# Two transformer layers with split-precision attention and gated feed-forward stages

A Trainium2 kernel in raw Bass, and a series of changes to it. Each change is traced through the code, then its result is given.

The kernel runs layer-0 attention, a layer-0 gated feed-forward stage, layer-1 attention and a closing layer-1 stage, each as a block with one instruction stream per engine. Most operands are kept as a high part and a low remainder; Scalar mostly writes the high part, Vector or Pool subtracts to get the low part, and Tensor mostly sums three products of the parts in PSUM. Sync streams weights and inputs into SBUF. Layer-0 attention loops over eight key/value groups per half batch, the FFN over seven weight groups, and layer-1 attention over eight batches in four turns each. Within a block, order between engines, and between most dependent instructions of one engine, comes from counted semaphores such as `k_lo`, `w_lo` and `xn_lo`.

## The inputs

The reference program's inputs, by name, type and shape:

~~~text
x: float32 [8, 128, 512]
ctx_4096: float32 [8, 128, 512]
mask_1x1xSxS2_bk0: bool [1, 1, 128, 128]
mask_Bx1x4096_ff1: float32 [8, 1, 512]
L0_xattn_Wq: float32 [512, 4096]
L0_xattn_Wk: float32 [512, 1024]
L0_xattn_Wv: float32 [512, 1024]
L0_xattn_Wo: float32 [4096, 512]
L0_ffn_gate_t: int32 [1792, 512]
L0_ffn_up_t: int32 [1792, 512]
L0_ffn_down_t: int32 [512, 1792]
L0_ffn_gate_s: float32 [1792]
L0_ffn_up_s: float32 [1792]
L0_ffn_down_s: float32 [512]
L1_xattn_Wq: float32 [64, 128]
L1_xattn_bq: float32 [64]
L1_xattn_Wk: float32 [64, 128]
L1_xattn_bk: float32 [64]
L1_xattn_Wv: float32 [64, 128]
L1_xattn_bv: float32 [64]
L1_xattn_Wo: float32 [128, 64]
L1_xattn_bo: float32 [128]
L1_ffn_W: float32 [512, 512]
L1_ffn_bias: float32 [512]
L1_ffn_A: float32 [16, 16, 512]
L1_ffn_Bf: float32 [16, 512, 16]
L1_ffn_coeffs: float32 [16]
L1_ffn_scales: float32 [16]
~~~

## The kernel

This version passes the check below. Parts that the changes do not touch are left out, as marked.

~~~python
from contextlib import ExitStack
import concourse.bass as bass
from concourse import mybir
F32 = mybir.dt.float32
F32R = mybir.dt.float32r
F16 = mybir.dt.float16
I32 = mybir.dt.int32
U8 = mybir.dt.uint8
ALU = mybir.AluOpType
ACT = mybir.ActivationFunctionType
AX = mybir.AxisListType
P = 128
B, S, D = 8, 128, 512
KT = D // P
NH, NKV = 32, 8
G = NH // NKV
DH = 128
HB = 4
HR = HB * S
TANH_SCALE = 0.08838834764831845 / 30.0
CAP = 30.0
EPS = 1e-5
BIG = 1e30
def raw(ap):
    return ap.bitcast(F32)
def stage_semaphores(nc, ctx, prefix):
# ... lines 27 to 31 left out
    def sem(name):
        made.append(nc.alloc_semaphore(prefix + name))
        return made[-1]
    return sem
def split_passes(hi_w, lo_w, hi_x, lo_x):
    return ((hi_w, lo_x), (lo_w, hi_x), (hi_w, hi_x))
# ... lines 38 to 52 left out
def prepare(nc, io, mem):
    with ExitStack() as ctx:
        sb = lambda name, shape, dt: ctx.enter_context(nc.sbuf_tensor(name, shape, dt))
# ... lines 56 to 61 left out
        count_ps = ctx.enter_context(nc.psum_tensor("count_ps", [P, S], F32))
# ... lines 63 to 108 left out
def layer0_attention(nc, io, mem):
    RING = 4
    FILLS = 4 * (NKV + 1)
    USES = 3 + 2 * NKV
    with ExitStack() as ctx:
        sb = lambda name, shape, dt: ctx.enter_context(nc.sbuf_tensor(name, shape, dt))
        ps = lambda name, shape=[P, 512]: ctx.enter_context(nc.psum_tensor(name, shape, F32))
# ... lines 116 to 155 left out
        def once(n, per):
            return half * per + n
        def head(g, per, n):
            return half * (NKV * per) + g * per + n
# ... lines 160 to 162 left out
        def heads(eng, body):
            body(0, True, False)
            with eng.Fori(1, NKV - 1) as g:
                body(g, False, False)
            body(NKV - 1, False, True)
# ... lines 168 to 189 left out
            def body(g, first, last):
                if not last:
                    sp.wait_ge(wk_hi, head(g, 1, 1))
                    sp.wait_ge(wk_lo, head(g, 1, 1))
                    sp.dma_start(raw_k[:], wk_d[:, :, bass.ds(g * DH + DH, DH)]).then_inc(raw_k_in, 16)
                    for j in range(4):
                        piece(wq_d[:, j:j + 1, bass.ds(g * 512 + 512, 512)], j, *((in_wa, fill(0, j + 1)) if first else (in_wo, fill(g - 1, j + 1))))
                for j in range(4):
                    piece(wo_d[:, bass.ds(g * G + j, 1), :], j, *((in_wo, fill(g - 1, j + 1)) if last else (in_wa, fill(g + 1, j + 1))))
# ... lines 199 to 235 left out
        def _(act):
# ... lines 237 to 251 left out
            def v_from(c, b):
                act.wait_ge(v_mm, once(4 * c + b + 1, 8))
                nc.scalar.activation(v_all[:, b, c * 512:(c + 1) * 512], proj_ps[b % 2][:], ACT.Copy).then_inc(v_out, 1)
            def wk_split(g):
                if not (isinstance(g, int) and g == 0):
# ... lines 257 to 266 left out
            def keys_hi(g):
                act.wait_ge(k_full, head(g, 1, 1))
                if not (isinstance(g, int) and g == 0):
                    act.wait_ge(s_mm, head(g, HB, 0))
                nc.scalar.activation(kT[0][:], rope_a[:, 1, :], ACT.Copy).then_inc(k_hi, 1)
            keys_hi(0)
            def inverse_hi(g):
                act.wait_ge(inv_done, head(g, 1, 1))
                nc.scalar.activation(rinv_s[0][:], rinv[:], ACT.Copy).then_inc(inv_hi, 1)
# ... lines 276 to 278 left out
            def body(g, first, last):
# ... lines 280 to 322 left out
                def out(b):
                    act.wait_ge(o_mm, head(g, HB, b + 1))
                    if not first:
                        act.wait_ge(o_lo, head(g, HB, b + 1 - HB))
                    nc.scalar.activation(o_raw[:, b, :], out_ps[b % 2][:], ACT.Copy).then_inc(o_out, 1)
                def split_wo(j):
                    hi_of(wo, wo_hi, j, landed_wo(g, last), (v_mm, once(8, 8)) if first else (y_mm, head(g, HB, 0)))
                tanh(0)
# ... lines 331 to 336 left out
                tanh(3)
                exp(2)
                out(0)
                exp(3)
                out(1)
                split_wo(0)
                split_wo(1)
                if not last:
                    keys_hi(g + 1)
                out(2)
                split_wo(2)
                out(3)
                split_wo(3)
            heads(act, body)
            inverse_hi(NKV - 1)
            for b in range(HB):
                norm_hi(NKV - 1, b)
        @block.vector
        def _(dve):
            for b in range(HB):
                nc.vector.tensor_scalar(xn[:, b:b + 1, :], mem["x_acc"][:, bass.ds(half * HB + b, 1), :],
                                        mem["mv"][:].rearrange("p b s -> p (b s)")[:, bass.ds((half * HB + b) * 2, 1)],
                                        mem["rstd"][:, bass.ds(half * HB + b, 1)], ALU.subtract, ALU.mult).then_inc(xn_done, 1)
            for b in range(HB):
                dve.wait_ge(xn_hi, once(b + 1, HB))
                nc.vector.tensor_tensor(xnT[1][:, :, b * S:(b + 1) * S], s_ps[b % 2][:].rearrange("p (k s) -> p k s", k=KT),
                                        raw(xnT[0][:, :, b * S:(b + 1) * S]), ALU.subtract).then_inc(xn_lo, 1)
            def wk_lo_of(g):
                dve.wait_ge(wk_hi, head(g, 1, 1))
                nc.vector.tensor_tensor(wk[1][:], raw_k[:], raw(wk[0][:]), ALU.subtract).then_inc(wk_lo, 1)
            def lo_of(dst, hi, done, j, use, count):
                dve.wait_ge(ring_in[j], use)
                dve.wait_ge(hi, count)
                nc.vector.tensor_tensor(dst[1][:, j, :], ring[:, j, :], raw(dst[0][:, j, :]), ALU.subtract).then_inc(done, 1)
            for j in range(4):
                lo_of(ctxT, ctx_hi, ctx_lo, j, landed(1), once(j + 1, 4))
# ... lines 373 to 379 left out
            def reciprocal(g):
                dve.wait_ge(sum_mm, head(g, 1, 1))
                nc.vector.reciprocal(rinv[:], sum_ps[0:HB, :]).then_inc(inv_done, 1)
            def inverse_lo(g):
                dve.wait_ge(inv_hi, head(g, 1, 1))
                nc.vector.tensor_tensor(rinv_s[1][:], rinv[:], raw(rinv_s[0][:]), ALU.subtract).then_inc(inv_lo, 1)
            def rotary(slot, src, cos, sin, done):
                a = rope_a[:, slot, :].rearrange("p (b t) -> p b t", b=HB)
# ... lines 388 to 391 left out
                nc.vector.tensor_tensor(r[0:64], s[64:128], wide(sin, 0, 64), ALU.mult)
                nc.vector.tensor_tensor(r[64:128], s[0:64], wide(sin, 64, 128), ALU.mult).then_inc(done, 1)
            def cosine(h):
                nc.vector.tensor_tensor(rope_a[:, h % 2, :].rearrange("p (b t) -> p b t", b=HB),
                                        proj_ps[h % 2][:].rearrange("p (b t) -> p b t", b=HB),
                                        mem["cos_q"][:].unsqueeze(1).to_broadcast([P, HB, S]), ALU.mult).then_inc(q_mul, 1)
            def norm(g, b):
                dve.wait_ge(rinv_mm, head(g, HB, b + 1))
                dve.wait_ge(o_out, head(g, HB, b + 1))
                nc.vector.tensor_tensor(o_raw[:, b, :], o_raw[:, b, :], rinv_ps[b][:], ALU.mult).then_inc(o_norm, 1)
            def norm_lo(g, b):
                dve.wait_ge(o_hi, head(g, HB, b + 1))
                nc.vector.tensor_tensor(oT[1][:, b, :], o_raw[:, b, :], raw(oT[0][:, b, :]), ALU.subtract).then_inc(o_lo, 1)
            def add_y(g, b):
                dve.wait_ge(y_mm, head(g, HB, b + 1))
                nc.vector.tensor_tensor(mem["x_acc"][:, bass.ds(half * HB + b, 1), :], mem["x_acc"][:, bass.ds(half * HB + b, 1), :],
                                        y_ps[b % 2][:].unsqueeze(1), ALU.add).then_inc(y_add, 1)
            def keys(g):
                dve.wait_ge(k_mm, head(g, 1, 1))
                if not (isinstance(g, int) and g == 0):
                    dve.wait_ge(q_lo, head(g, G, 0))
                rotary(1, k_ps, mem["cos_k"], mem["sin_k"], k_mul)
            def keys_add(g):
                dve.wait_ge(k_mul, head(g, 1, 1))
                nc.vector.tensor_tensor(rope_a[:, 1, :], rope_a[:, 1, :], rope_b[:, 1, :], ALU.add).then_inc(k_full, 1)
            def keys_lo(g):
                dve.wait_ge(k_hi, head(g, 1, 1))
                nc.vector.tensor_tensor(kT[1][:], rope_a[:, 1, :], raw(kT[0][:]), ALU.subtract).then_inc(k_lo, 1)
            keys(0)
            keys_add(0)
            def body(g, first, last):
                def queries(h):
                    dve.wait_ge(q_mm, head(g, G, h + 1))
                    if h >= 2:
                        dve.wait_ge(q_lo, head(g, G, h - 1))
                    elif h == 1:
                        dve.wait_ge(k_lo, head(g, 1, 1))
                    cosine(h)
                def queries_lo(h):
                    dve.wait_ge(q_hi, head(g, G, h + 1))
                    nc.vector.tensor_tensor(qT[1][:, h, :], rope_a[:, h % 2, :], raw(qT[0][:, h, :]), ALU.subtract).then_inc(q_lo, 1)
                def weights_lo(b):
                    dve.wait_ge(p_hi, head(g, HB, b + 1))
                    nc.vector.tensor_tensor(pT[1][:, b % 2, :], prob[:, b % 2, :], raw(pT[0][:, b % 2, :]), ALU.subtract).then_inc(p_lo, 1)
                if not first:
                    reciprocal(g - 1)
                queries(0)
                keys_lo(g)
                if not first:
                    dve.wait_ge(o_mm, head(g, HB, 0))
                else:
                    dve.wait_ge(v_out, once(8, 8))
                nc.vector.tensor_scalar(vg[0][:], v_all[:, :, bass.ds(g * DH, DH)], 1.0, None, ALU.mult).then_inc(vg_hi, 1)
                queries(1)
                if not first:
                    inverse_lo(g - 1)
                queries_lo(0)
                queries(2)
                if not first:
                    norm(g - 1, 0)
                queries_lo(1)
                if not first:
                    norm(g - 1, 1)
                    norm_lo(g - 1, 0)
                queries(3)
                queries_lo(2)
                if not first:
                    norm(g - 1, 2)
                    norm_lo(g - 1, 1)
                    norm(g - 1, 3)
                queries_lo(3)
                if not first:
                    norm_lo(g - 1, 2)
                    add_y(g - 1, 0)
                    norm_lo(g - 1, 3)
                    add_y(g - 1, 1)
                dve.wait_ge(vg_hi, head(g, 1, 1))
                nc.vector.tensor_tensor(vg[1][:], v_all[:, :, bass.ds(g * DH, DH)], raw(vg[0][:]), ALU.subtract).then_inc(vg_lo, 1)
                if not last:
                    wk_lo_of(g + 1)
                weights_lo(0)
                weights_lo(1)
                if not first:
                    add_y(g - 1, 2)
                    add_y(g - 1, 3)
                weights_lo(2)
                weights_lo(3)
                if not last:
                    keys(g + 1)
                    keys_add(g + 1)
            heads(dve, body)
            g = NKV - 1
            reciprocal(g)
            inverse_lo(g)
            for b in range(HB):
                norm(g, b)
            for b in range(HB):
                norm_lo(g, b)
            for b in range(HB):
                add_y(g, b)
        @block.tensor
        def _(pe):
            def product(out, w, x, wsl, xsl):
                n = 0
                for k in range(KT):
                    for a, c in split_passes(w[0], w[1], x[0], x[1]):
                        last = nc.tensor.matmul(out, wsl(a, k), xsl(c, k), start=(n == 0), stop=(n == 3 * KT - 1))
                        n += 1
                return last
            for b in range(HB):
                pe.wait_ge(xn_done, once(b + 1, HB))
                if b >= 2:
                    pe.wait_ge(xn_lo, once(b - 1, HB))
                for k in range(KT):
                    last = nc.tensor.transpose(s_ps[b % 2][:, k * S:(k + 1) * S], xn[:, b, k * P:(k + 1) * P], mem["ident"][:])
                last.then_inc(xn_tr, 1)
            for c in range(2):
                pe.wait_ge((wa_hi, wo_hi)[c], once(4, FILLS))
                pe.wait_ge((wa_lo, wo_lo)[c], once(4, FILLS))
                for b in range(HB):
                    if 4 * c + b >= 2:
                        pe.wait_ge(v_out, once(4 * c + b - 1, 8))
                    product(proj_ps[b % 2][:], ctxT, (wa, wo)[c], lambda a, k: a[:, k, b * S:(b + 1) * S], lambda a, k: a[:, k, :]).then_inc(v_mm, 1)
            def y_of(g, b, first, last):
# ... lines 516 to 527 left out
                last_mm.then_inc(y_mm, 1)
            def keys(g):
                pe.wait_ge(wk_lo, head(g, 1, 1))
                if not (isinstance(g, int) and g <= 1):
                    pe.wait_ge(y_add, head(g - 1, HB, 0))
                product(k_ps[:], wk, ctxT, lambda a, k: a[:, k, :], lambda a, k: a[:, k, :]).then_inc(k_mm, 1)
# ... lines 534 to 542 left out
            keys(0)
            pe.wait_ge(xn_lo, once(HB, HB))
            def body(g, first, last):
                pe.wait_ge(wa_hi, fill(g, 4))
                pe.wait_ge(wa_lo, fill(g, 4))
                for h in range(G):
# ... lines 549 to 554 left out
                    else:
                        pe.wait_ge(v_out, once(7 + h, 8))
                    product(proj_ps[h % 2][:], wa, xnT, lambda a, k: a[:, k, h * DH:(h + 1) * DH], lambda a, k: a[:, k, :]).then_inc(q_mm, 1)
                def scores(b):
                    if b == 0:
                        pe.wait_ge(k_lo, head(g, 1, 1))
                        pe.wait_ge(q_lo, head(g, G, G))
                    if b >= 2 or not first:
                        pe.wait_ge(s_tanh, head(g, HB, b - 1))
# ... lines 564 to 567 left out
                def outputs(b):
                    pe.wait_ge(p_lo, head(g, HB, b + 1))
                    if b == 0:
                        pe.wait_ge(vg_lo, head(g, 1, 1))
                    if b == 1:
                        pe.wait_ge(q_shift, head(g, G, G))
                    elif b >= 2:
                        pe.wait_ge(o_out, head(g, HB, b - 1))
                    for n, part in enumerate((pT[1], pT[0])):
                        last = nc.tensor.matmul(sum_ps[:], mem["pick"][:, b, :], part[:, b % 2, :],
                                                start=(b == 0 and n == 0), stop=(b == HB - 1 and n == 1))
                    if b == HB - 1:
                        last.then_inc(sum_mm, 1)
                    for n, (a, c) in enumerate(split_passes(vg[0], vg[1], pT[0], pT[1])):
                        last = nc.tensor.matmul(out_ps[b % 2][:], a[:, b, :], c[:, b % 2, :], start=(n == 0), stop=(n == 2))
                    last.then_inc(o_mm, 1)
# ... lines 584 to 614 left out
        def lo(b):
            dve.wait_ge(xn_hi, b + 1)
            nc.vector.tensor_tensor(columns(xnT[1], b), bank(b), raw(columns(xnT[0], b)), ALU.subtract).then_inc(xn_lo, 1)
# ... lines 618 to 637 left out
FF = 1792
FG = 2
NG = FF // (P * FG)
def layer0_ffn(nc, io, mem):
    with ExitStack() as ctx:
        sb = lambda name, shape, dt=F32: ctx.enter_context(nc.sbuf_tensor(f"ffn_{name}", shape, dt))
        ps = lambda name: ctx.enter_context(nc.psum_tensor(f"ffn_{name}", [P, 512], F32))
        sem = stage_semaphores(nc, ctx, "ffn_")
        FW = FG * P
# ... lines 647 to 674 left out
        def _(sp):
            sp.dma_start(w_raw["gate"][:], gate_d[:, :, 0:FW]).then_inc(w_in["gate"], 16)
            sp.dma_start(w_raw["up"][:], up_d[:, :, 0:FW]).then_inc(w_in["up"], 16)
            sp.dma_start(w_raw["down"][:], down_d[:, 0:FG, :]).then_inc(w_in["down"], 16)
            sp.dma_start(scales[:], io["gu_s"].rearrange("p (i s) -> p i s", i=NG)).then_inc(scales_in, 16)
            sp.dma_start(down_s[:], io["down_s"].rearrange("(o n) -> o n", o=1).to_broadcast([P, D])).then_inc(down_s_in, 16)
            with sp.Fori(0, NG - 1) as i:
                for name, src in (("gate", gate_d[:, :, bass.ds(i * FW + FW, FW)]), ("up", up_d[:, :, bass.ds(i * FW + FW, FW)]),
# ... lines 683 to 686 left out
        def _(pool):
            pool_ln(pool)
            pool.wait_ge(xn_lo, B)
            nc.gpsimd.memset(y_acc[:], 0.0).then_inc(cleared, 1)
        @block.scalar
        def _(act):
            def split(name, i):
                act.wait_ge(w_in[name], i * 16 + 16)
                nc.scalar.activation(w[name][0][:], w_raw[name][:], ACT.Copy).then_inc(w_hi[name], 1)
# ... lines 696 to 699 left out
            def body(i, first, last):
                act.wait_ge(now_set, i + 1)
                def gate(n):
                    act.wait_ge(gu_mm, i * 4 + (n + 1))
                    if n >= 2 or not first:
                        act.wait_ge(h_full, i * 4 + (n - 1))
                    t = n % 2
                    nc.scalar.activation(silu[:, n % 2, :], gate_ps[n % 2][:], ACT.Silu, scale=now[:, t:t + 1]).then_inc(silu_done, 1)
                def hi(n):
                    r, t = n // 2, n % 2
                    act.wait_ge(h_full, i * 4 + (n + 1))
                    if not first:
                        act.wait_ge(y_mm, i * B + (HB * (r + 1) - B))
                    nc.scalar.activation(hT[0][:, t, r * HR:(r + 1) * HR], hidden[:, n % 2, :], ACT.Copy).then_inc(h_hi, 1)
                gate(0)
                gate(1)
                hi(0)
                gate(2)
                hi(1)
                gate(3)
                hi(2)
                hi(3)
                if not last:
                    act.wait_ge(gu_mm, i * 4 + 4)
                    split("gate", i + 1)
                    split("up", i + 1)
                    act.wait_ge(y_mm, i * B + B)
                    split("down", i + 1)
            groups(act, body)
        @block.vector
        def _(dve):
            def split(name, i):
                dve.wait_ge(w_hi[name], i + 1)
                nc.vector.tensor_tensor(w[name][1][:], w_raw[name][:], raw(w[name][0][:]), ALU.subtract).then_inc(w_lo[name], 1)
            vector_ln(dve)
            split("gate", 0)
# ... lines 736 to 738 left out
            def body(i, first, last):
                nc.vector.tensor_scalar(now[:].unsqueeze(1), scales[:, bass.ds(i, 1), :] if not isinstance(i, int) else scales[:, i:i + 1, :],
                                        1.0, None, ALU.mult).then_inc(now_set, 1)
                dve.wait_ge(now_set, i + 1)
                def product(n):
                    dve.wait_ge(silu_done, i * 4 + (n + 1))
                    if n >= 2 or not first:
                        dve.wait_ge(h_lo, i * 4 + (n - 1))
                    t = n % 2
                    nc.vector.scalar_tensor_tensor(hidden[:, n % 2, :], up_ps[n % 2][:], now[:, FG + t:FG + t + 1], silu[:, n % 2, :],
                                                   ALU.mult, ALU.mult).then_inc(h_full, 1)
                def lo(n):
                    r, t = n // 2, n % 2
                    dve.wait_ge(h_hi, i * 4 + (n + 1))
                    nc.vector.tensor_tensor(hT[1][:, t, r * HR:(r + 1) * HR], hidden[:, n % 2, :],
                                            raw(hT[0][:, t, r * HR:(r + 1) * HR]), ALU.subtract).then_inc(h_lo, 1)
                product(0)
                product(1)
                lo(0)
                product(2)
                lo(1)
                product(3)
                lo(2)
                lo(3)
                if first:
                    dve.wait_ge(cleared, 1)
                for b in range(B):
                    dve.wait_ge(y_mm, i * B + (b + 1))
                    nc.vector.tensor_tensor(y_acc[:, b, :], y_acc[:, b, :], y_ps[b % 2][:], ALU.add).then_inc(y_add, 1)
                    if b == 1 and not last:
                        split("gate", i + 1)
                    if b == 3 and not last:
                        split("up", i + 1)
                if not last:
                    split("down", i + 1)
            groups(dve, body)
            dve.wait_ge(down_s_in, 16)
            dve.wait_ge(y_add, NG * B)
            for b in range(B):
                nc.vector.tensor_tensor(y_acc[:, b, :], y_acc[:, b, :], down_s[:], ALU.mult).then_inc(y_scaled, 1)
            for b in range(B):
                dve.wait_ge(y_scaled, b + 1)
                nc.vector.tensor_tensor(mem["x_acc"][:, b, :], mem["x_acc"][:, b, :], y_acc[:, b, :], ALU.add)
        @block.tensor
        def _(pe):
            tensor_ln(pe)
            def body(i, first, last):
                pe.wait_ge(w_lo["gate"], i + 1)
                pe.wait_ge(w_lo["up"], i + 1)
                if first:
                    pe.wait_ge(xn_lo, B)
# ... lines 790 to 802 left out
                for b in range(B):
                    if b % HB == 0:
                        pe.wait_ge(h_lo, i * 4 + (2 if b == 0 else 4))
                    if b >= 2 or not first:
                        pe.wait_ge(y_add, i * B + (b - 1))
# ... lines 808 to 817 left out
NP = D // P
HG = 4
PICKED = 3
VW = 32
NO_KEY = 1e9 * 8 ** 0.5
def layer1_attention(nc, io, mem):
    with ExitStack() as ctx:
        sb = lambda name, shape, dt=F32: ctx.enter_context(nc.sbuf_tensor(f"att_{name}", shape, dt))
        ps = lambda name, shape, dt=F32: ctx.enter_context(nc.psum_tensor(f"att_{name}", shape, dt))
# ... lines 827 to 867 left out
        block = ctx.enter_context(nc.Block())
        def among(b, firsts):
            return isinstance(b, int) and b < firsts
        def exists(b):
            return not (isinstance(b, int) and b >= B)
        def batches(eng, turn):
            def pair(b):
                for u in range(2):
                    for p in range(NP):
                        turn(b + u, u, p)
            pair(0)
            with eng.Fori(1, B // 2 - 1) as i:
                pair(i * 2)
            pair(B - 2)
        def after(b, p):
            return (b, p + 1) if p + 1 < NP else (b + 1, 0)
        @block.sync
        def _(sp):
# ... lines 886 to 888 left out
            sp.dma_start(bias[:], io["qk1_bias"]).then_inc(w_in, 16)
            sp.dma_start(bv[:], io["bv1"].rearrange("(o n) -> o n", o=1).to_broadcast([P, E1])).then_inc(w_in, 16)
            sp.dma_start(own[:], io["own"]).then_inc(w_in, 16)
            sp.dma_start(mem["seen_all"][:].rearrange("p b n -> p (b n)"),
                         io["key_mask"].rearrange("b o n -> (b o n)").rearrange("(o n) -> o n", o=1).to_broadcast([P, B * D])).then_inc(seen_in, 16)
            with sp.Fori(0, B - 1) as b:
                sp.wait_ge(ctx_lo, b + 1)
                sp.dma_start(ctx_raw[:].unsqueeze(1), io["ctx"].rearrange("b d s -> d b s")[:, bass.ds(b + 1, 1), :]).then_inc(ctx_in, 16)
        @block.gpsimd
        def _(pool):
            pool_ln(pool)
            nc.gpsimd.memset(qk_wide[:], 0.0).then_inc(prep, 1)
            nc.gpsimd.memset(vT[:], 1.0).then_inc(ones_set, 1)
            pool.wait_ge(w_in, 80)
            def rows_lo(b):
                pool.wait_ge(xn_hi, b + 1)
                nc.gpsimd.tensor_tensor(xn_s[1][:], xn[:, 0, :], raw(xn_s[0][:]), ALU.subtract).then_inc(xn_lo, 1)
            def context_lo(b):
                pool.wait_ge(ctx_hi, b + 1)
                nc.gpsimd.tensor_tensor(ctx_s[1][:], ctx_raw[:], raw(ctx_s[0][:]), ALU.subtract).then_inc(ctx_lo, 1)
            def queries_lo(b, u):
                pool.wait_ge(q_hi, b * 2 + 2)
                pool.wait_ge(ctx_lo, b + 1)
                nc.gpsimd.tensor_tensor(q_s[u][64:96], q_full[64:96], raw(q_s[u][64:96]), ALU.subtract).then_inc(q_lo, 1)
            def place(b, u):
                pool.wait_ge(q_lo, b + 1)
                pool.wait_ge(k_lo, b + 1)
                if not among(b, 2):
                    pool.wait_ge(s_mm, (b - 1) * NP)
                for g in range(2):
                    for h in (2, 3):
                        last = nc.gpsimd.tensor_tensor(k_own[u][:, g, :, h, :], raw(k_s[:, g, :]).rearrange("p (a j) -> p a j", a=NP),
                                                       own[:, h:h + 1].unsqueeze(2).to_broadcast([P, NP, P]), ALU.mult)
                last.then_inc(own_b, 1)
            def values_rest(b, u, n):
                pool.wait_ge((v1, v2)[n], b + 1)
                nc.gpsimd.tensor_tensor(v_rest[:], (v_full, v_rest)[n][:], vT[:, u, :, :, n * DH1:(n + 1) * DH1], ALU.subtract).then_inc(rest, 1)
            rows_lo(0)
            context_lo(0)
            queries_lo(0, 0)
            place(0, 0)
            values_rest(0, 0, 0)
            values_rest(0, 0, 1)
            rows_lo(1)
            context_lo(1)
            def turn(b, u, p):
                if exists(b + 1):
                    if p == 1:
                        queries_lo(b + 1, 1 - u)
                    elif p == 2:
                        place(b + 1, 1 - u)
                        if exists(b + 2):
                            rows_lo(b + 2)
                    elif p == 3:
                        values_rest(b + 1, 1 - u, 0)
                        values_rest(b + 1, 1 - u, 1)
                if exists(b + 2) and p == 3:
                    context_lo(b + 2)
            batches(pool, turn)
        @block.scalar
        def _(act):
            act.wait_ge(wide, 2)
            nc.scalar.activation(qk_s[0][:], qk_wide[:].rearrange("p a t e -> p a (t e)"), ACT.Copy).then_inc(wide_hi, 1)
            nc.scalar.activation(wv_s[0][:], wv_raw[:], ACT.Copy).then_inc(wv_hi, 1)
            def rows_hi(b):
                act.wait_ge(xn_full, b + 1)
                if not among(b, 1):
# ... lines 956 to 962 left out
            def queries(b, u, g):
                act.wait_ge(q_mm, b * 2 + (g + 1))
                if not among(b, 1):
                    act.wait_ge(q_lo, b)
                if not among(b, 2):
                    act.wait_ge(s_mm, (b - 1) * NP)
                nc.scalar.activation(q_full[:, g, :], f_ps[:], ACT.Identity, bias=bias[:, g:g + 1]).then_inc(q_out, 1)
                nc.scalar.activation(q_s[u][:, g, :], f_ps[:], ACT.Identity, bias=bias[:, g:g + 1]).then_inc(q_hi, 1)
            def keys_hi(b):
                act.wait_ge(k_out, b * 2 + 2)
                if not among(b, 1):
                    act.wait_ge(own_a, b)
                    act.wait_ge(own_b, b)
                nc.scalar.activation(k_s[:], k_full[:], ACT.Identity, bias=bias[:, 4:5]).then_inc(k_hi, 1)
            def values(b, u, n):
                if n == 0:
                    act.wait_ge(v_out, b + 1)
                    if not among(b, 2):
                        act.wait_ge(o_mm, (b - 1) * NP)
                else:
                    act.wait_ge(rest, b * 2 + n)
                nc.scalar.activation(vT[:, u, :, :, n * DH1:(n + 1) * DH1], (v_full if n == 0 else v_rest)[:], ACT.Copy).then_inc((v1, v2, v3)[n], 1)
            def exp(b, p):
                act.wait_ge(s_sub, b * NP + (p + 1))
                nc.scalar.activation(prob[:, p % 2], prob[:, p % 2], ACT.Exp, scale=DH1 ** -0.5).then_inc(p_exp, 1)
# ... lines 988 to 1004 left out
            def turn(b, u, p):
                if p == 0 and exists(b + 1):
                    queries(b + 1, 1 - u, 0)
                if p == 3 and exists(b + 1):
                    values(b + 1, 1 - u, 0)
                turned_hi(b, p)
                if p == 1 and exists(b + 1):
                    keys_hi(b + 1)
                if exists(after(b, p)[0]):
                    exp(*after(b, p))
                if p == 0 and exists(b + 1):
                    queries(b + 1, 1 - u, 1)
                if p == 2 and exists(b + 2):
                    rows_hi(b + 2)
                if p == 3 and exists(b + 1):
                    values(b + 1, 1 - u, 1)
                if p == 3 and exists(b + 2):
                    context_hi(b + 2)
                if p == 3 and exists(b + 1):
                    values(b + 1, 1 - u, 2)
            batches(act, turn)
        @block.vector
        def _(dve):
# ... lines 1028 to 1030 left out
            for n in range(2):
                nc.vector.tensor_copy(qk_wide[:, 2 * n:2 * n + 2, 0:3, :],
                                      qk_raw[:, n, :].rearrange("p (g e) -> p g e", g=2).unsqueeze(2).to_broadcast([P, 2, 3, 32])).then_inc(wide, 1)
            dve.wait_ge(wide_hi, 1)
            nc.vector.tensor_tensor(qk_s[1][:], qk_wide[:].rearrange("p a t e -> p a (t e)"), raw(qk_s[0][:]), ALU.subtract).then_inc(wide_lo, 1)
            dve.wait_ge(wv_hi, 1)
            nc.vector.tensor_tensor(wv_s[1][:], wv_raw[:], raw(wv_s[0][:]), ALU.subtract).then_inc(wv_lo, 1)
            dve.wait_ge(ln_sems[3], 1)
            def rows(b):
                if not among(b, 1):
                    dve.wait_ge(k_out, b * 2)
                    dve.wait_ge(xn_lo, b)
                else:
                    dve.wait_ge(seen_in, 16)
                nc.vector.tensor_scalar(seen[:], mem["seen_all"][:, bass.ds(b, 1), :], 0.0, None, ALU.is_gt).then_inc(is_seen, 1)
                nc.vector.tensor_scalar(xn[:], mem["x_acc"][:, bass.ds(b, 1), :], mem["mv"][:].rearrange("p b s -> p (b s)")[:, bass.ds(b * 2, 1)],
                                        mem["rstd"][:, bass.ds(b, 1)], ALU.subtract, ALU.mult).then_inc(xn_full, 1)
            def keys(b, g):
                dve.wait_ge(k_mm, b * 2 + (g + 1))
                if g == 0:
                    dve.wait_ge(is_seen, b + 1)
                    if not among(b, 1):
                        dve.wait_ge(k_lo, b)
                nc.vector.scalar_tensor_tensor(k_full[:, g, :], f_ps[:], bias[:, 2 + g:3 + g], seen[:, 0, :], ALU.add, ALU.mult).then_inc(k_out, 1)
            def keys_lo(b):
                dve.wait_ge(k_hi, b + 1)
                nc.vector.tensor_tensor(k_s[32:64], k_full[32:64], raw(k_s[32:64]), ALU.subtract).then_inc(k_lo, 1)
            def place(b, u):
                dve.wait_ge(k_lo, b + 1)
                if not among(b, 2):
                    dve.wait_ge(s_mm, (b - 1) * NP)
                for g in range(2):
                    for h in (0, 1):
                        last = nc.vector.tensor_scalar(k_own[u][:, g, :, h, :], raw(k_s[:, g, :]).rearrange("p (a j) -> p a j", a=NP),
                                                       own[:, h:h + 1], None, ALU.mult)
                last.then_inc(own_a, 1)
            def values(b):
                dve.wait_ge(v_mm, b + 1)
                if not among(b, 1):
                    dve.wait_ge(v3, b)
                nc.vector.tensor_tensor(v_full[:], f_ps[:, 0:NP * E1].rearrange("p (a h c) -> p a h c", a=NP, h=H1),
                                        bv[:].rearrange("p (h c) -> p h c", h=H1).unsqueeze(1).to_broadcast([P, NP, H1, DH1]), ALU.add).then_inc(v_out, 1)
            def centre(b, p):
                dve.wait_ge(s_mm, b * NP + (p + 1))
                scores = sc_ps[p % 2][:].rearrange("p g (h j) -> p (g h) j", h=HG)
                early = among(b, 1) and p < 2
                if not early:
                    dve.wait_ge(s_sub, b * NP + (p - 1))
                nc.vector.tensor_reduce(top[:, p % 2, :], scores, AX.X, ALU.max).then_inc(top_done, 1)
                dve.wait_ge(top_done, b * NP + (p + 1))
                if not early:
                    dve.wait_ge(t_mm, b * (2 * NP) + (2 * p - 2))
                nc.vector.tensor_tensor(prob[:, p % 2], scores, top[:, p % 2, :].unsqueeze(2).to_broadcast([P, H1, P]),
                                        ALU.subtract).then_inc(s_sub, 1)
# ... lines 1085 to 1089 left out
            def outputs(b, n):
                dve.wait_ge(o_mm, b * NP + (2 * n + 2))
                if not (among(b, 1) and n == 0):
                    dve.wait_ge(o_done, b * 2 + n)
                outs = o_ps[:].rearrange("p a h c -> p (a h) c")
                nc.vector.tensor_reduce(o_sum[:], outs[:, :, 0:PICKED * DH1].rearrange("p n (t c) -> p n c t", t=PICKED),
                                        AX.X, ALU.add).then_inc(o_added, 1)
                nc.vector.reciprocal(rsum[:], outs[:, :, PICKED * DH1]).then_inc(o_inv, 1)
                dve.wait_ge(o_added, b * 2 + (n + 1))
                dve.wait_ge(o_inv, b * 2 + (n + 1))
                nc.vector.tensor_tensor(mem["o_all"][:, bass.ds(b * (NP * H1) + n * (2 * H1), 2 * H1), :], o_sum[:],
                                        rsum[:].unsqueeze(2).to_broadcast([P, 2 * H1, DH1]), ALU.mult).then_inc(o_done, 1)
            rows(0)
            keys(0, 0)
            keys(0, 1)
            rows(1)
            keys_lo(0)
            place(0, 0)
            values(0)
            centre(0, 0)
            def turn(b, u, p):
                if p == 3 and exists(b + 1):
                    values(b + 1)
                if p == 2 and exists(b + 1):
                    keys_lo(b + 1)
                if exists(after(b, p)[0]):
                    centre(*after(b, p))
                if p == 2 and exists(b + 1):
                    place(b + 1, 1 - u)
                if p == 1 and exists(b + 1):
                    keys(b + 1, 1)
                turned_lo(b, p)
                if p == 1 and exists(b + 2):
                    rows(b + 2)
                if p == 0:
                    if not among(b, 1):
                        outputs(b - 1, 1)
                    if exists(b + 1):
                        keys(b + 1, 0)
                if p == 2:
                    outputs(b, 0)
            batches(dve, turn)
            outputs(B - 1, 1)
        @block.tensor
        def _(pe):
            pe.wait_ge(wide_lo, 1)
            pe.wait_ge(wv_lo, 1)
            pe.wait_ge(ones_set, 1)
            def project(b, n):
                if n == 0:
                    pe.wait_ge(xn_lo, b + 1)
                    if not among(b, 1):
                        pe.wait_ge(v_out, b)
                elif n < 3:
                    pe.wait_ge(q_hi, b * 2 + n)
                else:
                    pe.wait_ge(k_out, b * 2 + 1)
                for m, (a, c) in enumerate(split_passes(qk_s[0], qk_s[1], xn_s[0], xn_s[1])):
                    last = nc.tensor.matmul(f_ps[:], a[:, n, :], c[:], start=(m == 0), stop=(m == 2))
                last.then_inc(q_mm if n < 2 else k_mm, 1)
            def values(b):
                pe.wait_ge(ctx_lo, b + 1)
                pe.wait_ge(k_out, b * 2 + 2)
                for p in range(NP):
                    for m, (a, c) in enumerate(split_passes(ctx_s[0], ctx_s[1], wv_s[0], wv_s[1])):
                        last = nc.tensor.matmul(f_ps[:, p * E1:(p + 1) * E1], a[:, p * P:(p + 1) * P], c[:], start=(m == 0), stop=(m == 2))
                last.then_inc(v_mm, 1)
            def scores(b, u, p):
                if p == 0:
                    pe.wait_ge(q_lo, b + 1)
                    pe.wait_ge(own_a, b + 1)
                    pe.wait_ge(own_b, b + 1)
# ... lines 1162 to 1176 left out
            def outputs(b, u, p):
                pe.wait_ge(t_lo, b * (2 * NP) + (2 * p + 2))
                if p == 0:
                    pe.wait_ge(v3, b + 1)
                if p % 2 == 0 and not (among(b, 1) and p == 0):
                    pe.wait_ge(o_done, b * 2 + p // 2)
                for h in range(H1):
                    for n in range(2):
                        last = nc.tensor.matmul(o_ps[:, p % 2, h, 0:PICKED * DH1 + 1], pT[n][:, p % 2, h, :],
                                                vT[:, u, p, h, 0:PICKED * DH1 + 1], start=(n == 0), stop=(n == 1))
                last.then_inc(o_mm, 1)
# ... lines 1188 to 1191 left out
            def turn(b, u, p):
                follows = after(b, p)
                if exists(follows[0]):
                    scores(follows[0], u if p + 1 < NP else 1 - u, follows[1])
                if exists(b + 1) and p < 2:
                    project(b + 1, 3 * p)
                turned(b, p)
                if exists(b + 1) and p == 0:
                    project(b + 1, 1)
                if p > 0:
                    outputs(b, u, p - 1)
                elif not among(b, 1):
                    outputs(b - 1, 1 - u, NP - 1)
                if exists(b + 1) and p == 0:
                    project(b + 1, 2)
                if exists(b + 1) and p == 2:
                    values(b + 1)
            batches(pe, turn)
            outputs(B - 1, 1, NP - 1)
def layer1_rest(nc, io, mem, out):
    NE = 2
    with ExitStack() as ctx:
        sb = lambda name, shape, dt=F32: ctx.enter_context(nc.sbuf_tensor(f"rest_{name}", shape, dt))
        ps = lambda name: ctx.enter_context(nc.psum_tensor(f"rest_{name}", [P, 512], F32))
# ... lines 1216 to 1299 left out
            def lo(b):
                dve.wait_ge(g_hi, b + 1)
                nc.vector.tensor_tensor(gelu_s[1][:, b % 2, :], gelu[:, b % 2, :], raw(gelu_s[0][:, b % 2, :]), ALU.subtract).then_inc(g_lo, 1)
# ... lines 1303 to 1327 left out
            def turn(b):
                if b >= 2:
                    pe.wait_ge(g_done, b - 1)
                for p in range(NP):
                    last = nc.tensor.transpose(o_t_ps[b % 2][0:E1, p * P:(p + 1) * P],
                                               mem["o_all"][:, (b * NP + p) * H1:(b * NP + p + 1) * H1, :].rearrange("p h c -> p (h c)"),
                                               mem["ident"][:])
                last.then_inc(o_t, 1)
# ... lines 1336 to 1374 left out
def build(nc, io, out):
    with ExitStack() as ctx:
        sb = lambda name, shape, dt=F32: ctx.enter_context(nc.sbuf_tensor(name, shape, dt))
# ... lines 1378 to 1407 left out
def kernel(**inputs):
# ... lines 1409 to 1442 left out
    io = {n: nc.dram_tensor(f"in_{n}", a.shape, mybir.dt.from_np(a.dtype), kind="ExternalInput").ap()
          for n, a in arrays.items()}
    out = nc.dram_tensor("out", (B, S, D), F32, kind="ExternalOutput").ap()
# ... lines 1446 to 1449 left out
~~~

## The check

Each version is built for the chip and then run in the instruction-level simulator with its race detector on. The run must end, and the outputs must be finite and agree with the reference within bounds. A version can fail by a data race (a PSUM bank conflict among them), a semaphore race, a deadlock, NaN or inf, wrong values, a read of memory that it has not written, or a refusal by the build. The simulator fills memory that was never written with NaN and refuses most reads of bytes that still belong to an earlier tile.

## Change 1, to the kernel above

~~~diff
--- before.py
+++ after.py
@@ -343,10 +343,10 @@
                 split_wo(1)
                 if not last:
                     keys_hi(g + 1)
+                split_wo(2)
+                split_wo(3)
                 out(2)
-                split_wo(2)
                 out(3)
-                split_wo(3)
             heads(act, body)
             inverse_hi(NKV - 1)
             for b in range(HB):
@@ -419,6 +419,7 @@
                 nc.vector.tensor_tensor(kT[1][:], rope_a[:, 1, :], raw(kT[0][:]), ALU.subtract).then_inc(k_lo, 1)
             keys(0)
             keys_add(0)
+            keys_lo(0)
             def body(g, first, last):
                 def queries(h):
                     dve.wait_ge(q_mm, head(g, G, h + 1))
@@ -436,7 +437,6 @@
                 if not first:
                     reciprocal(g - 1)
                 queries(0)
-                keys_lo(g)
                 if not first:
                     dve.wait_ge(o_mm, head(g, HB, 0))
                 else:
@@ -447,10 +447,9 @@
                     inverse_lo(g - 1)
                 queries_lo(0)
                 queries(2)
+                queries_lo(1)
                 if not first:
                     norm(g - 1, 0)
-                queries_lo(1)
-                if not first:
                     norm(g - 1, 1)
                     norm_lo(g - 1, 0)
                 queries(3)
@@ -462,13 +461,14 @@
                 queries_lo(3)
                 if not first:
                     norm_lo(g - 1, 2)
-                    add_y(g - 1, 0)
                     norm_lo(g - 1, 3)
-                    add_y(g - 1, 1)
                 dve.wait_ge(vg_hi, head(g, 1, 1))
                 nc.vector.tensor_tensor(vg[1][:], v_all[:, :, bass.ds(g * DH, DH)], raw(vg[0][:]), ALU.subtract).then_inc(vg_lo, 1)
                 if not last:
                     wk_lo_of(g + 1)
+                if not first:
+                    add_y(g - 1, 0)
+                    add_y(g - 1, 1)
                 weights_lo(0)
                 weights_lo(1)
                 if not first:
@@ -478,7 +478,10 @@
                 weights_lo(3)
                 if not last:
                     keys(g + 1)
+                if not last:
                     keys_add(g + 1)
+                if not last:
+                    keys_lo(g + 1)
             heads(dve, body)
             g = NKV - 1
             reciprocal(g)
@@ -760,6 +763,9 @@
                 product(3)
                 lo(2)
                 lo(3)
+                if not last:
+                    split("gate", i + 1)
+                    split("up", i + 1)
                 if first:
                     dve.wait_ge(cleared, 1)
                 for b in range(B):
~~~

Some layer-0 attention work on Scalar and Vector is reordered, `keys_lo` runs right after `keys_add`, and the FFN vector body gains `split("gate", i + 1)` and `split("up", i + 1)` ahead of its `y_acc` loop. Two things are to be checked: whether `w_lo["gate"]` and `w_lo["up"]` rise exactly once per weight group, and whether `keys_lo(g + 1)` writes `kT[1]` only after group `g`'s scores have read it.

Before the loop, `split("gate", 0)` brings `w_lo["gate"]` to 1. In body 0 the added `split("gate", i + 1)` waits for `w_hi["gate"]` at 2, writes `w["gate"][1]` and raises the count to 2. The loop keeps the same call under `if b == 1 and not last:`, and the one for up under `if b == 3 and not last:`. Each count therefore rises by two per group, where `pe.wait_ge(w_lo["gate"], i + 1)` assumes one.

`keys_lo(g + 1)` waits on `k_hi`, and `keys_hi(g + 1)` waits on `s_mm` at `head(g + 1, HB, 0)`, which covers group `g`. `kT[1]` is safe.

The second gate subtraction overwrites the first one's output, and its `w_hi` wait is already met. Between the two, Vector waits only on `w_hi["up"]` at 2, on `cleared` and on `y_mm` at 1 and 2. Tensor's first y products wait on `h_lo` at 2, which is `lo(1)`, issued before the first split. None of these waits needs that split to be complete, and the Trainium skill's VectorE page says the drain between Vector instructions is no data-visibility fence. The two gate writes race.

Verdict: it fails with a data race.

Result: the version failed with a data race.

~~~text
RaceCondition: Single-core race (core 0)
WRITE(ffn_gate_lo) without proper synchronization with prior op WRITE(ffn_gate_lo) which is DVE instruction #661, but this WRITE is only synchronized with DVE instructions through #658.
Prior Instruction I-2746 : DVE TensorTensor wait:S[ffn_gate_hi]>=2 out=[dt.float32r@ffn_gate_lo_set:[[1024, 128], [1, 1024]]] in=[dt.int32@ffn_gate_raw_set:[[1024, 128], [1, 1024]], dt.float32@ffn_gate_hi_set:[[1024, 128], [1, 1024]]] op=AluOpType.subtract  update:S[ffn_gate_lo]++1
Current Instruction I-2755 : DVE TensorTensor wait:S[ffn_gate_hi]>=2 out=[dt.float32r@ffn_gate_lo_set:[[1024, 128], [1, 1024]]] in=[dt.int32@ffn_gate_raw_set:[[1024, 128], [1, 1024]], dt.float32@ffn_gate_hi_set:[[1024, 128], [1, 1024]]] op=AluOpType.subtract  update:S[ffn_gate_lo]++1
~~~

## Change 2, to the kernel above

~~~diff
--- before.py
+++ after.py
@@ -343,10 +343,10 @@
                 split_wo(1)
                 if not last:
                     keys_hi(g + 1)
+                split_wo(2)
+                split_wo(3)
                 out(2)
-                split_wo(2)
                 out(3)
-                split_wo(3)
             heads(act, body)
             inverse_hi(NKV - 1)
             for b in range(HB):
@@ -419,6 +419,7 @@
                 nc.vector.tensor_tensor(kT[1][:], rope_a[:, 1, :], raw(kT[0][:]), ALU.subtract).then_inc(k_lo, 1)
             keys(0)
             keys_add(0)
+            keys_lo(0)
             def body(g, first, last):
                 def queries(h):
                     dve.wait_ge(q_mm, head(g, G, h + 1))
@@ -436,7 +437,6 @@
                 if not first:
                     reciprocal(g - 1)
                 queries(0)
-                keys_lo(g)
                 if not first:
                     dve.wait_ge(o_mm, head(g, HB, 0))
                 else:
@@ -447,10 +447,9 @@
                     inverse_lo(g - 1)
                 queries_lo(0)
                 queries(2)
+                queries_lo(1)
                 if not first:
                     norm(g - 1, 0)
-                queries_lo(1)
-                if not first:
                     norm(g - 1, 1)
                     norm_lo(g - 1, 0)
                 queries(3)
@@ -462,13 +461,14 @@
                 queries_lo(3)
                 if not first:
                     norm_lo(g - 1, 2)
-                    add_y(g - 1, 0)
                     norm_lo(g - 1, 3)
-                    add_y(g - 1, 1)
                 dve.wait_ge(vg_hi, head(g, 1, 1))
                 nc.vector.tensor_tensor(vg[1][:], v_all[:, :, bass.ds(g * DH, DH)], raw(vg[0][:]), ALU.subtract).then_inc(vg_lo, 1)
                 if not last:
                     wk_lo_of(g + 1)
+                if not first:
+                    add_y(g - 1, 0)
+                    add_y(g - 1, 1)
                 weights_lo(0)
                 weights_lo(1)
                 if not first:
@@ -478,7 +478,10 @@
                 weights_lo(3)
                 if not last:
                     keys(g + 1)
+                if not last:
                     keys_add(g + 1)
+                if not last:
+                    keys_lo(g + 1)
             heads(dve, body)
             g = NKV - 1
             reciprocal(g)
@@ -760,15 +763,14 @@
                 product(3)
                 lo(2)
                 lo(3)
+                if not last:
+                    split("gate", i + 1)
+                    split("up", i + 1)
                 if first:
                     dve.wait_ge(cleared, 1)
                 for b in range(B):
                     dve.wait_ge(y_mm, i * B + (b + 1))
                     nc.vector.tensor_tensor(y_acc[:, b, :], y_acc[:, b, :], y_ps[b % 2][:], ALU.add).then_inc(y_add, 1)
-                    if b == 1 and not last:
-                        split("gate", i + 1)
-                    if b == 3 and not last:
-                        split("up", i + 1)
                 if not last:
                     split("down", i + 1)
             groups(dve, body)
@@ -943,6 +945,7 @@
                         values_rest(b + 1, 1 - u, 0)
                         values_rest(b + 1, 1 - u, 1)
                 if exists(b + 2) and p == 3:
+                    rows_lo(b + 2)
                     context_lo(b + 2)
             batches(pool, turn)
         @block.scalar
~~~

Layer-0 attention steps are reordered, the FFN gate and up splits move ahead of the `y_acc` loop, and layer 1's Pool `turn` gains `rows_lo(b + 2)` at `p == 3`. Two things are to be checked: whether the moved FFN splits wait on nothing that the `y_acc` loop must first release, and whether `xn_lo` rises once per batch, as the waits in `project` and `rows` count it.

On Vector, `split(name, i + 1)` waits only on `w_hi[name]` at `i + 2`. Scalar produces that after `act.wait_ge(gu_mm, i * 4 + 4)` and ahead of `act.wait_ge(y_mm, i * B + B)`. `product(3)` already depended on `gu_mm` at that count through `gate(3)`. The moved splits need nothing from the `y_acc` loop, and each is called once per body.

Pool's `turn` keeps `rows_lo(b + 2)` at `p == 2` and calls it again at `p == 3`. For batch 2, in the turns of batch 0, the first call raises `xn_lo` to 3. Tensor's `project(2, 0)` waits on `xn_lo` at 3 and `v_out` at 2, then reads `xn_s[1]`.

The second call waits only on `xn_hi` at 3, already met. Before it, `values_rest(1, ...)` waits on `v1` and `v2`, which come after `v_out` reaches 2, the same point that releases `project(2, 0)`. Pool therefore rewrites `xn_s[1]` with no wait on Tensor's reads of it: a race. The extra increment also lets `project(3, 0)`, asking for 4, pass without `rows_lo(3)`, but that is a batch later.

Verdict: it fails with a data race.

Result: the version failed with a data race.

~~~text
RaceCondition: Single-core race (core 0)
WRITE(att_xn_lo) without proper synchronization with prior op READ(att_xn_lo) which is PE instruction #3774, but this WRITE is only synchronized with PE instructions through #3755.
Prior Instruction I-4955 :  PE Matmult wait:S[att_v_out]>=2 out=[dt.float32@att_f_set:[[512, 128], [1, 512]]] in=[dt.float32r@att_xn_lo_set:[[512, 128], [1, 512]], dt.float32r@att_qk_hi_set:[[512, 128], [1, 128]]] start_tensor_calc=True stop_tensor_calc=False tile_size=(128, 128) tile_position=(0, 0) 
Current Instruction I-3583 :  PL TensorTensor wait:S[att_xn_hi]>=3 out=[dt.float32r@att_xn_lo_set:[[512, 128], [1, 512]]] in=[dt.float32@att_xn_set:[[512, 128], [1, 512]], dt.float32@att_xn_hi_set:[[512, 128], [1, 512]]] op=AluOpType.subtract  update:S[att_xn_lo]++1
~~~

## Change 3, to the kernel above

This one passes the check and is taken as given; later changes start from it.

~~~diff
--- before.py
+++ after.py
@@ -343,10 +343,10 @@
                 split_wo(1)
                 if not last:
                     keys_hi(g + 1)
+                split_wo(2)
+                split_wo(3)
                 out(2)
-                split_wo(2)
                 out(3)
-                split_wo(3)
             heads(act, body)
             inverse_hi(NKV - 1)
             for b in range(HB):
@@ -419,6 +419,7 @@
                 nc.vector.tensor_tensor(kT[1][:], rope_a[:, 1, :], raw(kT[0][:]), ALU.subtract).then_inc(k_lo, 1)
             keys(0)
             keys_add(0)
+            keys_lo(0)
             def body(g, first, last):
                 def queries(h):
                     dve.wait_ge(q_mm, head(g, G, h + 1))
@@ -436,7 +437,6 @@
                 if not first:
                     reciprocal(g - 1)
                 queries(0)
-                keys_lo(g)
                 if not first:
                     dve.wait_ge(o_mm, head(g, HB, 0))
                 else:
@@ -447,10 +447,9 @@
                     inverse_lo(g - 1)
                 queries_lo(0)
                 queries(2)
+                queries_lo(1)
                 if not first:
                     norm(g - 1, 0)
-                queries_lo(1)
-                if not first:
                     norm(g - 1, 1)
                     norm_lo(g - 1, 0)
                 queries(3)
@@ -462,13 +461,14 @@
                 queries_lo(3)
                 if not first:
                     norm_lo(g - 1, 2)
-                    add_y(g - 1, 0)
                     norm_lo(g - 1, 3)
-                    add_y(g - 1, 1)
                 dve.wait_ge(vg_hi, head(g, 1, 1))
                 nc.vector.tensor_tensor(vg[1][:], v_all[:, :, bass.ds(g * DH, DH)], raw(vg[0][:]), ALU.subtract).then_inc(vg_lo, 1)
                 if not last:
                     wk_lo_of(g + 1)
+                if not first:
+                    add_y(g - 1, 0)
+                    add_y(g - 1, 1)
                 weights_lo(0)
                 weights_lo(1)
                 if not first:
@@ -478,7 +478,10 @@
                 weights_lo(3)
                 if not last:
                     keys(g + 1)
+                if not last:
                     keys_add(g + 1)
+                if not last:
+                    keys_lo(g + 1)
             heads(dve, body)
             g = NKV - 1
             reciprocal(g)
@@ -760,15 +763,14 @@
                 product(3)
                 lo(2)
                 lo(3)
+                if not last:
+                    split("gate", i + 1)
+                    split("up", i + 1)
                 if first:
                     dve.wait_ge(cleared, 1)
                 for b in range(B):
                     dve.wait_ge(y_mm, i * B + (b + 1))
                     nc.vector.tensor_tensor(y_acc[:, b, :], y_acc[:, b, :], y_ps[b % 2][:], ALU.add).then_inc(y_add, 1)
-                    if b == 1 and not last:
-                        split("gate", i + 1)
-                    if b == 3 and not last:
-                        split("up", i + 1)
                 if not last:
                     split("down", i + 1)
             groups(dve, body)
~~~

## Change 4, on top of change 3

~~~diff
--- before.py
+++ after.py
@@ -902,6 +902,11 @@
             nc.gpsimd.memset(qk_wide[:], 0.0).then_inc(prep, 1)
             nc.gpsimd.memset(vT[:], 1.0).then_inc(ones_set, 1)
             pool.wait_ge(w_in, 80)
+            pool.wait_ge(seen_in, 16)
+            def is_seen_of(b):
+                if not among(b, 1):
+                    pool.wait_ge(k_out, b * 2)
+                nc.gpsimd.tensor_scalar(seen[:], mem["seen_all"][:, bass.ds(b, 1), :], 0.0, None, ALU.is_gt).then_inc(is_seen, 1)
             def rows_lo(b):
                 pool.wait_ge(xn_hi, b + 1)
                 nc.gpsimd.tensor_tensor(xn_s[1][:], xn[:, 0, :], raw(xn_s[0][:]), ALU.subtract).then_inc(xn_lo, 1)
@@ -910,27 +915,27 @@
                 nc.gpsimd.tensor_tensor(ctx_s[1][:], ctx_raw[:], raw(ctx_s[0][:]), ALU.subtract).then_inc(ctx_lo, 1)
             def queries_lo(b, u):
                 pool.wait_ge(q_hi, b * 2 + 2)
-                pool.wait_ge(ctx_lo, b + 1)
                 nc.gpsimd.tensor_tensor(q_s[u][64:96], q_full[64:96], raw(q_s[u][64:96]), ALU.subtract).then_inc(q_lo, 1)
             def place(b, u):
-                pool.wait_ge(q_lo, b + 1)
                 pool.wait_ge(k_lo, b + 1)
                 if not among(b, 2):
                     pool.wait_ge(s_mm, (b - 1) * NP)
                 for g in range(2):
-                    for h in (2, 3):
-                        last = nc.gpsimd.tensor_tensor(k_own[u][:, g, :, h, :], raw(k_s[:, g, :]).rearrange("p (a j) -> p a j", a=NP),
-                                                       own[:, h:h + 1].unsqueeze(2).to_broadcast([P, NP, P]), ALU.mult)
+                    for h in (1, 2, 3):
+                        last = nc.gpsimd.tensor_scalar(k_own[u][:, g, :, h, :], raw(k_s[:, g, :]).rearrange("p (a j) -> p a j", a=NP),
+                                                       own[:, h:h + 1], None, ALU.mult)
                 last.then_inc(own_b, 1)
             def values_rest(b, u, n):
                 pool.wait_ge((v1, v2)[n], b + 1)
                 nc.gpsimd.tensor_tensor(v_rest[:], (v_full, v_rest)[n][:], vT[:, u, :, :, n * DH1:(n + 1) * DH1], ALU.subtract).then_inc(rest, 1)
+            is_seen_of(0)
             rows_lo(0)
             context_lo(0)
             queries_lo(0, 0)
             place(0, 0)
             values_rest(0, 0, 0)
             values_rest(0, 0, 1)
+            is_seen_of(1)
             rows_lo(1)
             context_lo(1)
             def turn(b, u, p):
@@ -939,12 +944,11 @@
                         queries_lo(b + 1, 1 - u)
                     elif p == 2:
                         place(b + 1, 1 - u)
-                        if exists(b + 2):
-                            rows_lo(b + 2)
                     elif p == 3:
                         values_rest(b + 1, 1 - u, 0)
                         values_rest(b + 1, 1 - u, 1)
                 if exists(b + 2) and p == 3:
+                    rows_lo(b + 2)
                     context_lo(b + 2)
             batches(pool, turn)
         @block.scalar
@@ -1016,7 +1020,7 @@
                     exp(*after(b, p))
                 if p == 0 and exists(b + 1):
                     queries(b + 1, 1 - u, 1)
-                if p == 2 and exists(b + 2):
+                if p == 3 and exists(b + 2):
                     rows_hi(b + 2)
                 if p == 3 and exists(b + 1):
                     values(b + 1, 1 - u, 1)
@@ -1062,9 +1066,8 @@
                 if not among(b, 2):
                     dve.wait_ge(s_mm, (b - 1) * NP)
                 for g in range(2):
-                    for h in (0, 1):
-                        last = nc.vector.tensor_scalar(k_own[u][:, g, :, h, :], raw(k_s[:, g, :]).rearrange("p (a j) -> p a j", a=NP),
-                                                       own[:, h:h + 1], None, ALU.mult)
+                    last = nc.vector.tensor_scalar(k_own[u][:, g, :, 0, :], raw(k_s[:, g, :]).rearrange("p (a j) -> p a j", a=NP),
+                                                   own[:, 0:1], None, ALU.mult)
                 last.then_inc(own_a, 1)
             def values(b):
                 dve.wait_ge(v_mm, b + 1)
@@ -1112,17 +1115,14 @@
             def turn(b, u, p):
                 if p == 3 and exists(b + 1):
                     values(b + 1)
+                if exists(after(b, p)[0]):
+                    centre(*after(b, p))
+                if p == 1 and exists(b + 1):
+                    keys(b + 1, 1)
                 if p == 2 and exists(b + 1):
                     keys_lo(b + 1)
-                if exists(after(b, p)[0]):
-                    centre(*after(b, p))
-                if p == 2 and exists(b + 1):
                     place(b + 1, 1 - u)
-                if p == 1 and exists(b + 1):
-                    keys(b + 1, 1)
                 turned_lo(b, p)
-                if p == 1 and exists(b + 2):
-                    rows(b + 2)
                 if p == 0:
                     if not among(b, 1):
                         outputs(b - 1, 1)
@@ -1130,6 +1130,8 @@
                         keys(b + 1, 0)
                 if p == 2:
                     outputs(b, 0)
+                    if exists(b + 2):
+                        rows(b + 2)
             batches(dve, turn)
             outputs(B - 1, 1)
         @block.tensor
~~~

Pool gains `is_seen_of` for the first two batches and one more `k_own` head, its `queries_lo` and `place` each lose a wait, and layer 1's row steps move later. Two things are to be checked: whether each batch's `seen` is written once, with `is_seen` counting it once, and whether `queries_lo` and `place` stay ordered without their waits on `ctx_lo` and `q_lo`.

Pool's new `is_seen_of(0)` writes `seen` and increments `is_seen`. Vector's `rows(b)` still holds its own `nc.vector.tensor_scalar(seen[:], ...)` with `.then_inc(is_seen, 1)`. For batch 0, `rows(0)` waits on `seen_in` at 16 and Pool waits on `w_in` at 80 and `seen_in` at 16; neither waits on the other's write. `seen` has two unordered writers, and `is_seen` reaches 2 for batch 0. That already meets the 2 that `keys(1, 0)` asks for, so the wait no longer proves batch 1's mask is in place.

`ctx_lo` and `q_lo` are raised by Pool itself. `queries_lo` touches `q_full` and `q_s`, and `place` touches `k_s`, `own` and `k_own`, so neither removed wait carried a buffer. What goes is Pool's completion wait between consecutive instructions, which the Trainium skill's GPSIMD page says queue order does not replace across Q7 cores.

Any effect of that begins at `queries_lo(0, 0)`. `is_seen_of(0)` stands earlier in Pool's queue, so the double write of `seen` is met first, and it is a data race.

Verdict: it fails with a data race.

Result: the version failed with a data race.

~~~text
RaceCondition: Single-core race (core 0)
WRITE(att_seen) without proper synchronization with prior op WRITE(att_seen) which is DVE instruction #825, but this WRITE is only synchronized with DVE instructions through #820.
Prior Instruction I-4146 : DVE TensorScalarPtr wait:S[att_seen_in]>=16 out=[dt.float32@att_seen_set:[[512, 128], [1, 512]]] in=[dt.float32@seen_all_set:[[4096, 128], [1, 512]], 0] op0=AluOpType.is_gt reverse0=False op1=AluOpType.bypass reverse1=False apply_transpose=False is_tensor_scalar_addr=False is_scalar_tensor_tensor=False is_tensor_tensor_scan=False negate_second_output=False  update:S[att_is_seen]++1
[cut]
~~~

## Change 5, on top of change 3

~~~diff
--- before.py
+++ after.py
@@ -437,19 +437,21 @@
                 if not first:
                     reciprocal(g - 1)
                 queries(0)
+                keys_lo(g)
                 if not first:
                     dve.wait_ge(o_mm, head(g, HB, 0))
                 else:
-                    dve.wait_ge(v_out, once(8, 8))
+                    dve.wait_ge(v_out, once(4, 8))
                 nc.vector.tensor_scalar(vg[0][:], v_all[:, :, bass.ds(g * DH, DH)], 1.0, None, ALU.mult).then_inc(vg_hi, 1)
                 queries(1)
                 if not first:
                     inverse_lo(g - 1)
                 queries_lo(0)
                 queries(2)
+                if not first:
+                    norm(g - 1, 0)
                 queries_lo(1)
                 if not first:
-                    norm(g - 1, 0)
                     norm(g - 1, 1)
                     norm_lo(g - 1, 0)
                 queries(3)
@@ -461,14 +463,13 @@
                 queries_lo(3)
                 if not first:
                     norm_lo(g - 1, 2)
+                    add_y(g - 1, 0)
                     norm_lo(g - 1, 3)
+                    add_y(g - 1, 1)
                 dve.wait_ge(vg_hi, head(g, 1, 1))
                 nc.vector.tensor_tensor(vg[1][:], v_all[:, :, bass.ds(g * DH, DH)], raw(vg[0][:]), ALU.subtract).then_inc(vg_lo, 1)
                 if not last:
                     wk_lo_of(g + 1)
-                if not first:
-                    add_y(g - 1, 0)
-                    add_y(g - 1, 1)
                 weights_lo(0)
                 weights_lo(1)
                 if not first:
~~~

In the layer-0 vector body, `keys_lo(g)` is called after `queries(0)`, the first group's `v_out` wait drops to `once(4, 8)`, and `norm` and `add_y` calls move earlier. Two things are to be checked: whether the first four `v_out` increments cover every `v_all` column that group 0 copies into `vg[0]`, and whether `k_lo` rises once per group, as `queries(1)` and `scores` count it.

`v_from(c, b)` waits on `v_mm` at `4 * c + b + 1` and fills columns `c * 512` to `(c + 1) * 512` of `v_all[:, b, ...]`. Counts 1 to 4 are therefore `c = 0` for all four `b`, columns 0 to 511. Group 0 copies columns 0 to 127 into `vg[0]`, so `once(4, 8)` covers what it reads.

`keys_lo(0)` still runs once before `body`, and `keys_lo(g + 1)` still ends every body but the last. The added `keys_lo(g)` makes a second call for each group. In group 0, the call that takes `k_lo` to 2 stands before `queries(1)`, which asks for 1; in group 1 the required 2 is met by that duplicate before `keys_lo(1)` runs.

The first clash comes in body 0. The earlier call writes `kT[1]`; then `queries(0)` waits on `q_mm`, and the added call waits on `k_hi` at 1, already met. `k_hi` orders it after `keys_add(0)`, not after the earlier `keys_lo(0)`, and no wait on `k_lo` stands between. Both stores carry the same bytes in this group, so no value there changes; the unordered second write is still a race under the check.

Verdict: it fails with a data race.

Result: the version failed with a data race.

~~~text
RaceCondition: Single-core race (core 0)
WRITE(kT_lo) without proper synchronization with prior op WRITE(kT_lo) which is DVE instruction #54, but this WRITE is only synchronized with DVE instructions through #53.
Prior Instruction I-1350 : DVE TensorTensor wait:S[l0_k_hi]>=R[DVE_tmp_1317] out=[dt.float32r@kT_lo_set:[[512, 128], [1, 512]]] in=[dt.float32@rope_a_set+512:[[1024, 128], [1, 512]], dt.float32@kT_hi_set:[[512, 128], [1, 512]]] op=AluOpType.subtract  update:S[l0_k_lo]++1
Current Instruction I-1358 : DVE TensorTensor wait:S[l0_k_hi]>=R[DVE_tmp_1317] out=[dt.float32r@kT_lo_set:[[512, 128], [1, 512]]] in=[dt.float32@rope_a_set+512:[[1024, 128], [1, 512]], dt.float32@kT_hi_set:[[512, 128], [1, 512]]] op=AluOpType.subtract  update:S[l0_k_lo]++1
~~~

## Change 6, on top of change 3

~~~diff
--- before.py
+++ after.py
@@ -902,6 +902,11 @@
             nc.gpsimd.memset(qk_wide[:], 0.0).then_inc(prep, 1)
             nc.gpsimd.memset(vT[:], 1.0).then_inc(ones_set, 1)
             pool.wait_ge(w_in, 80)
+            pool.wait_ge(seen_in, 16)
+            def is_seen_of(b):
+                if not among(b, 1):
+                    pool.wait_ge(k_out, b * 2)
+                nc.gpsimd.tensor_scalar(seen[:], mem["seen_all"][:, bass.ds(b, 1), :], 0.0, None, ALU.is_gt).then_inc(is_seen, 1)
             def rows_lo(b):
                 pool.wait_ge(xn_hi, b + 1)
                 nc.gpsimd.tensor_tensor(xn_s[1][:], xn[:, 0, :], raw(xn_s[0][:]), ALU.subtract).then_inc(xn_lo, 1)
@@ -918,19 +923,21 @@
                 if not among(b, 2):
                     pool.wait_ge(s_mm, (b - 1) * NP)
                 for g in range(2):
-                    for h in (2, 3):
-                        last = nc.gpsimd.tensor_tensor(k_own[u][:, g, :, h, :], raw(k_s[:, g, :]).rearrange("p (a j) -> p a j", a=NP),
-                                                       own[:, h:h + 1].unsqueeze(2).to_broadcast([P, NP, P]), ALU.mult)
+                    for h in (1, 2, 3):
+                        last = nc.gpsimd.tensor_scalar(k_own[u][:, g, :, h, :], raw(k_s[:, g, :]).rearrange("p (a j) -> p a j", a=NP),
+                                                       own[:, h:h + 1], None, ALU.mult)
                 last.then_inc(own_b, 1)
             def values_rest(b, u, n):
                 pool.wait_ge((v1, v2)[n], b + 1)
                 nc.gpsimd.tensor_tensor(v_rest[:], (v_full, v_rest)[n][:], vT[:, u, :, :, n * DH1:(n + 1) * DH1], ALU.subtract).then_inc(rest, 1)
+            is_seen_of(0)
             rows_lo(0)
             context_lo(0)
             queries_lo(0, 0)
             place(0, 0)
             values_rest(0, 0, 0)
             values_rest(0, 0, 1)
+            is_seen_of(1)
             rows_lo(1)
             context_lo(1)
             def turn(b, u, p):
@@ -939,12 +946,12 @@
                         queries_lo(b + 1, 1 - u)
                     elif p == 2:
                         place(b + 1, 1 - u)
-                        if exists(b + 2):
-                            rows_lo(b + 2)
                     elif p == 3:
                         values_rest(b + 1, 1 - u, 0)
                         values_rest(b + 1, 1 - u, 1)
                 if exists(b + 2) and p == 3:
+                    is_seen_of(b + 2)
+                    rows_lo(b + 2)
                     context_lo(b + 2)
             batches(pool, turn)
         @block.scalar
@@ -1016,7 +1023,7 @@
                     exp(*after(b, p))
                 if p == 0 and exists(b + 1):
                     queries(b + 1, 1 - u, 1)
-                if p == 2 and exists(b + 2):
+                if p == 3 and exists(b + 2):
                     rows_hi(b + 2)
                 if p == 3 and exists(b + 1):
                     values(b + 1, 1 - u, 1)
@@ -1040,11 +1047,7 @@
             dve.wait_ge(ln_sems[3], 1)
             def rows(b):
                 if not among(b, 1):
-                    dve.wait_ge(k_out, b * 2)
                     dve.wait_ge(xn_lo, b)
-                else:
-                    dve.wait_ge(seen_in, 16)
-                nc.vector.tensor_scalar(seen[:], mem["seen_all"][:, bass.ds(b, 1), :], 0.0, None, ALU.is_gt).then_inc(is_seen, 1)
                 nc.vector.tensor_scalar(xn[:], mem["x_acc"][:, bass.ds(b, 1), :], mem["mv"][:].rearrange("p b s -> p (b s)")[:, bass.ds(b * 2, 1)],
                                         mem["rstd"][:, bass.ds(b, 1)], ALU.subtract, ALU.mult).then_inc(xn_full, 1)
             def keys(b, g):
@@ -1062,9 +1065,8 @@
                 if not among(b, 2):
                     dve.wait_ge(s_mm, (b - 1) * NP)
                 for g in range(2):
-                    for h in (0, 1):
-                        last = nc.vector.tensor_scalar(k_own[u][:, g, :, h, :], raw(k_s[:, g, :]).rearrange("p (a j) -> p a j", a=NP),
-                                                       own[:, h:h + 1], None, ALU.mult)
+                    last = nc.vector.tensor_scalar(k_own[u][:, g, :, 0, :], raw(k_s[:, g, :]).rearrange("p (a j) -> p a j", a=NP),
+                                                   own[:, 0:1], None, ALU.mult)
                 last.then_inc(own_a, 1)
             def values(b):
                 dve.wait_ge(v_mm, b + 1)
@@ -1112,17 +1114,14 @@
             def turn(b, u, p):
                 if p == 3 and exists(b + 1):
                     values(b + 1)
+                if exists(after(b, p)[0]):
+                    centre(*after(b, p))
+                if p == 1 and exists(b + 1):
+                    keys(b + 1, 1)
                 if p == 2 and exists(b + 1):
                     keys_lo(b + 1)
-                if exists(after(b, p)[0]):
-                    centre(*after(b, p))
-                if p == 2 and exists(b + 1):
                     place(b + 1, 1 - u)
-                if p == 1 and exists(b + 1):
-                    keys(b + 1, 1)
                 turned_lo(b, p)
-                if p == 1 and exists(b + 2):
-                    rows(b + 2)
                 if p == 0:
                     if not among(b, 1):
                         outputs(b - 1, 1)
@@ -1130,6 +1129,8 @@
                         keys(b + 1, 0)
                 if p == 2:
                     outputs(b, 0)
+                    if exists(b + 2):
+                        rows(b + 2)
             batches(dve, turn)
             outputs(B - 1, 1)
         @block.tensor
~~~

Layer 1's `seen` computation moves from Vector's `rows` to Pool's `is_seen_of`, Pool takes one more `k_own` head, and the row steps for batch `b + 2` run later. Two things are to be checked: whether `k_out` and `is_seen` order each `seen` write against the `keys` calls around it, and whether the later `rows`, `rows_hi` and `rows_lo` reach `project(b + 2, 0)` without a circular wait.

`seen` now has one writer: `is_seen_of(0)` and `is_seen_of(1)` before the turns, then `is_seen_of(b + 2)` at `p == 3`, so `is_seen` rises once per batch. `keys(b, 0)` waits on `is_seen` at `b + 1`, and `keys(b, 1)` follows it. Each adds one to `k_out`, so Pool's wait on `k_out` at `b * 2` holds the next write until both calls for the previous batch have read the mask.

For batch `b + 2`, `rows` runs at `p == 2` and needs `xn_lo` at `b + 2`, from the previous batch's `p == 3` or, when `b` is 0, from the `rows_lo(1)` before the turns. `rows_hi` at `p == 3` needs that `xn_full`, and Scalar's `keys_hi(b + 1)` ahead of it waited on `k_out` at 2b + 4, so Tensor has finished with the old `xn_s`. Pool passes `values_rest`, whose `v1` and `v2` come from batch `b + 1`, then `is_seen_of` with `k_out` at 2b + 4, then `rows_lo`. Those two keys come from `p == 0` and `p == 1`. `project(b + 2, 0)` runs in the next batch's first turn, and none of these row steps waits on that turn.

Verdict: it passes the check.

Result: the version passed the check.
